# A change to a kernel

A Trainium2 kernel in Tile for eight cores. Each change is traced through the code before it is run; then its result is given, and at the end why.

## The inputs

From the reference program:

~~~python
kernel_name = 'mk_xattn_ffn_d1_seqx_r4_f4103c'
~~~

The reference program's inputs, by name, type and shape, before any split over the cores:

~~~text
x: bfloat16 [4, 512, 512]
ctx_512: bfloat16 [4, 512, 128]
L0_xattn_W_k: bfloat16 [128, 128]
L0_xattn_b_k: bfloat16 [128]
L0_xattn_ln_gamma: bfloat16 [512]
L0_xattn_ln_beta: bfloat16 [512]
L0_ffn_Wg: bfloat16 [8, 512]
L0_ffn_W1: bfloat16 [8, 352, 512]
L0_ffn_W2: bfloat16 [8, 352, 512]
L0_ffn_W3: bfloat16 [8, 512, 352]
~~~

## The kernel

This version passes the check below.

~~~python
from contextlib import ExitStack
import concourse.bass as bass
from concourse import mybir
from concourse.libnrt import (
    TRN2_NUM_CORES_PER_NODE,
    CoreAddress,
    get_dma_mask_from_physical,
    logical_to_physical_core_id,
)
from concourse.masks import make_identity
BF = mybir.dt.bfloat16
F32 = mybir.dt.float32
ALU = mybir.AluOpType
ACTF = mybir.ActivationFunctionType
AX = mybir.AxisListType
C = 48
NJ = C // 16
HS = [(0, 128), (128, 128), (256, 96)]
PARTS = [[(0, 512)], [(0, 256), (256, 512)]]
GROUP = [list(range(8))]
def input_shard_spec():
    return {
        "x": (("core_a", "core_b"), "hbm", None),
        "ctx_512": (("core_a", "core_b"), None, None),
    }
def kernel(tc, ins, outs):
    nc = tc.nc
    x, ctx = ins["x"], ins["ctx_512"]
    wk, gam, bet = ins["L0_xattn_W_k"], ins["L0_xattn_ln_gamma"], ins["L0_xattn_ln_beta"]
    wg, w1, w2, w3 = (ins["L0_ffn_" + n] for n in ("Wg", "W1", "W2", "W3"))
    out = outs[0]
    with tc.sbuf_pool(name="sb", bufs=1) as sb, ExitStack() as stack, tc.sbuf_pool(name="wk", bufs=2) as wp, \
            tc.psum_pool(name="ps", bufs=2) as ps:
        ctxn = sb.tile([128, 4, 128], BF, name="ctxn")
        nc.sync.dma_start(out=ctxn[:], in_=ctx[0].rearrange("(p c) d -> p c d", c=4))
        xin = sb.tile([128, 2, 512], BF, name="xin")
        xv = x[0].rearrange("(t p) d -> p t d", p=128)
        nc.scalar.dma_start(out=xin[:, 0], in_=xv[:, 0])
        wkn = sb.tile([128, 128], BF, name="wkn")
        nc.sync.dma_start(out=wkn[:], in_=wk[:, :])
        nc.scalar.preload_act_table_set("natural_log_exp_and_others")
        nc.sync.dma_start(out=xin[:, 1], in_=xv[:, 1])
        gb = sb.tile([128, 2, 512], BF, name="gb")
        nc.sync.dma_start(out=gb[:, 0], in_=gam[:].partition_broadcast(128))
        nc.sync.dma_start(out=gb[:, 1], in_=bet[:].partition_broadcast(128))
        wgn = sb.tile([8, 512], BF, name="wgn")
        nc.sync.dma_start(out=wgn[:], in_=wg[:, :])
        wr = [sb.tile([128, 3, 512], BF, name=f"wr{i}") for i in range(2)]
        w3r = sb.tile([128, 4, 352], BF, name="w3r")
        def load_expert(e, wr, w3r):
            one = bass.ds(e, 1)
            for i, w in enumerate((w1, w2)):
                nc.sync.dma_start(out=wr[i][:, 0:2], in_=w[one, 0:256].rearrange("e (i p) d -> p (e i) d", p=128))
                nc.sync.dma_start(out=wr[i][:96, 2], in_=w[one, 256:352].rearrange("e p d -> (e p) d"))
            nc.sync.dma_start(out=w3r[:], in_=w3[one].rearrange("e (k p) h -> p (e k) h", p=128))
        load_expert(nc.sync.partition_id(), wr, w3r)
        idb = sb.tile([128, 128], BF, name="idb")
        make_identity(nc, idb[:])
        mean = sb.tile([128, 128], BF, name="mean")
        nc.vector.memset(mean[:], 1.0 / 512)
        flag = sb.tile([1, 9], mybir.dt.int32, name="flag")
        wsrc = sb.tile([128, 512], BF, name="wsrc")
        nc.vector.memset(wsrc[:], 0.0)
        mhalf = sb.tile([128, 1], F32, name="mhalf")
        nc.gpsimd.memset(mhalf[:], -0.5)
        tri = sb.tile([128, 128], BF, name="tri")
        nc.gpsimd.memset(tri[:], 1.0)
        nc.gpsimd.affine_select(out=tri[:], in_=tri[:], compare_op=ALU.is_gt, fill=0.0, base=0,
                                pattern=[[1, 128]], channel_multiplier=-1)
        iota = sb.tile([128, C], BF, name="iota")
        nc.gpsimd.iota(iota[:], pattern=[[1, C]], base=1, channel_multiplier=0,
                       allow_small_or_imprecise_dtypes=True)
        def pst(shape, dt, tag):
            return ps.tile(shape, dt, tag=tag, name=tag)
        def copy(eng, dst, src):
            if eng is nc.scalar:
                eng.copy(dst, src)
            else:
                eng.tensor_copy(dst, src)
        cc = sb.tile([128, 4, 128], BF, name="cc")
        am = sb.tile([128, 128], BF, name="am")
        cT = sb.tile([128, 4, 128], BF, name="cT")
        bT = sb.tile([128, 4, 128], BF, name="bT")
        bTg = sb.tile([128, 4, 128], BF, name="bTg")
        wgh = sb.tile([128, 2, 4, 8], BF, name="wgh")
        xTs = [sb.tile([128, 4, 128], BF, name=f"xT{t}") for t in range(2)]
        def cp(row):
            return row.rearrange("q (p c) -> q c p", c=4)
        def warm(n, cols=256):
            w_ps = pst([128, 512], F32, "y")
            for _ in range(n):
                nc.tensor.matmul(w_ps[:, :cols], lhsT=mean[:], rhs=wsrc[:, :cols], start=True, stop=True)
        def x_t(t):
            xt_ps = pst([128, 4, 128], BF, "tp")
            for c in range(4):
                nc.tensor.transpose(xt_ps[:, c], xin[:, t, c::4], idb[:])
            nc.scalar.copy(xTs[t][:], xt_ps[:])
        def keys():
            cT_ps = pst([128, 4, 128], BF, "tp")
            for c in range(4):
                nc.tensor.transpose(cT_ps[:, c], ctxn[:, c], idb[:])
            mc_ps = pst([128, 1], F32, "y")
            for c in range(4):
                nc.tensor.matmul(mc_ps[:], lhsT=ctxn[:, c], rhs=mean[:, 0:1], start=(c == 0), stop=(c == 3))
            m_ps = pst([128, 128], F32, "y")
            for c in range(4):
                nc.tensor.matmul(m_ps[:], lhsT=mean[:], rhs=ctxn[:, c], start=(c == 0), stop=(c == 3))
            mc = sb.tile([128, 1], F32, name="mc")
            nc.vector.tensor_copy(mc[:], mc_ps[:])
            nc.vector.tensor_scalar(cT[:], cT_ps[:], mc[:], None, ALU.subtract)
            nc.vector.tensor_tensor(cc[:], ctxn[:], m_ps[:].unsqueeze(1).broadcast_to([128, 4, 128]), ALU.subtract)
            T0.bn()
            a_ps = pst([128, 128], F32, "y")
            nc.tensor.matmul(a_ps[:], lhsT=wkn[:], rhs=wkn[:], start=True, stop=True)
            nc.scalar.copy(am[:], a_ps[:])
            x_t(0)
            b_ps = pst([128, 512], F32, "b")
            nc.tensor.matmul(b_ps[:], lhsT=am[:], rhs=cT[:].rearrange("d c p -> d (c p)"), start=True, stop=True)
            router_t()
            bv = b_ps[:].rearrange("d (c p) -> d c p", c=4)
            nc.scalar.copy(bT[:], bv)
            nc.vector.tensor_mul(bTg[:], bv, cp(gb[:, 0]))
        wgr = sb.tile([128, 4, 8], BF, name="wgr")
        def router_t():
            wg_ps = pst([128, 4, 8], BF, "tp")
            for c in range(4):
                nc.tensor.transpose(wg_ps[:, c], wgn[:, c::4], idb[:8, :8])
            nc.vector.tensor_copy(wgr[:], wg_ps[:])
        def router_w():
            wm_ps = pst([128, 8], F32, "y")
            for c in range(4):
                nc.tensor.matmul(wm_ps[:], lhsT=mean[:], rhs=wgr[:, c], start=(c == 0), stop=(c == 3))
            wgc = sb.tile([128, 4, 8], F32, name="wgc")
            nc.vector.tensor_tensor(wgc[:], wgr[:], wm_ps[:].unsqueeze(1).broadcast_to([128, 4, 8]), ALU.subtract)
            nc.vector.tensor_copy(wgh[:, 0], wgc[:])
            nc.vector.tensor_tensor(wgh[:, 1], wgc[:], wgh[:, 0], ALU.subtract)
        xr = [sb.tile([128, 8, 4, C], BF, name=f"xr{t}") for t in range(2)]
        yr = [[sb.tile([128, NJ, d1 - d0], BF, name=f"yr{t}{i}") for i, (d0, d1) in enumerate(PARTS[t])]
              for t in range(2)]
        oall = [[sb.tile([128, 8, d1 - d0], BF, name=f"oall{t}{i}") for i, (d0, d1) in enumerate(PARTS[t])]
                for t in range(2)]
        for o in oall[0] + oall[1]:
            nc.gpsimd.memset(o[:].bitcast(F32), 0.0)
        cl = stack.enter_context(tc.collective(
            replica_groups=GROUP, sems=10, shared_outs=[b[:] for b in (*xr, *yr[0], *yr[1], *oall[0], *oall[1])]))
        eps2 = sb.tile([128, 1], F32, name="eps2")
        nc.vector.memset(eps2[:], 1e-5)
        def rsqrt(out, var, eps, eng):
            if eng is nc.scalar:
                nc.scalar.activation(out[:], var[:], ACTF.Ln, bias=eps)
                nc.scalar.activation(out[:], out[:], ACTF.Exp, scale=-0.5)
                return
            nc.gpsimd.tensor_scalar(out[:], var[:], eps, None, ALU.add)
            nc.gpsimd.tensor_tensor(out[:], out[:], mhalf[:], ALU.pow)
        class Tok:
            def __init__(self, t):
                self.t = t
                self.xT, self.xi = xTs[t], xin[:, t]
            def new(self, name, shape, dt=F32):
                setattr(self, name, sb.tile(shape, dt, name=f"{name}_{self.t}"))
                return getattr(self, name)
            def bn(self):
                st, mv = self.new("st", [128, 6]), self.new("mv", [128, 2])
                nc.vector.bn_stats(st[:], self.xi)
                nc.vector.bn_aggr(mv[:], st[:])
                nc.vector.tensor_scalar(self.new("eb", [128, 1])[:], mv[:, 1:2], 512e-6, 512e-6 * 1e-5,
                                        ALU.mult, ALU.add)
                nc.vector.tensor_scalar(self.new("nm2", [128, 1])[:], mv[:, 0:1], -1.0, -1.0 / 512,
                                        ALU.mult, ALU.add)
            def u(self):
                u_ps = pst([128, 128], F32, "y")
                for c in range(4):
                    nc.tensor.matmul(u_ps[:], lhsT=cc[:, c], rhs=self.xT[:, c], start=(c == 0), stop=(c == 3))
                nc.scalar.copy(self.new("us", [128, 128], BF)[:], u_ps[:])
            def s(self):
                self.s_ps, self.g_ps = pst([128, 512], F32, "a"), pst([128, 512], F32, "b")
                for dst, m in ((self.s_ps, bT), (self.g_ps, bTg)):
                    nc.tensor.matmul(dst[:], lhsT=self.us[:], rhs=m[:].rearrange("d c p -> d (c p)"),
                                     start=True, stop=True)
            def sx(self):
                sx_ps = pst([128, 8], F32, "y")
                for i in range(2):
                    for c in range(4):
                        nc.tensor.matmul(sx_ps[:], lhsT=self.xT[:, c], rhs=wgh[:, i, c],
                                         start=(i + c == 0), stop=(i + c == 4))
                nc.vector.tensor_copy(self.new("sxs", [128, 8])[:], sx_ps[:])
            def sq(self):
                junk, ssq = self.new("junk", [128, 512], BF), self.new("ssq", [128, 1])
                nc.scalar.activation(junk[:], self.s_ps[:], ACTF.Square, scale=512 ** -0.5, accum_out=ssq[:])
                rsqrt(self.new("rs", [128, 1]), ssq, self.eb[:], nc.scalar)
            def center(self):
                nc.gpsimd.tensor_scalar(self.new("xc", [128, 512])[:], self.xi, self.nm2[:], None, ALU.add)
            def z(self):
                nc.vector.scalar_tensor_tensor(self.new("zs", [128, 4, 128])[:],
                                               self.g_ps[:].rearrange("t (c p) -> t c p", c=4), self.rs[:],
                                               cp(gb[:, 1]), ALU.mult, ALU.add)
            def mx(self):
                nc.vector.tensor_reduce(self.new("nmx", [128, 1])[:], self.zs[:].rearrange("t c p -> t (c p)"),
                                        AX.X, ALU.max, negate=True)
            def ex(self):
                nc.scalar.activation(self.new("es", [128, 4, 128], BF)[:], self.zs[:], ACTF.Exp, bias=self.nmx[:],
                                     accum_out=self.new("den", [128, 1])[:])
            def et(self):
                self.et_ps = pst([128, 4, 128], BF, "tp")
                for c in range(4):
                    nc.tensor.transpose(self.et_ps[:, c], self.es[:, c], idb[:])
            def x1(self):
                ri = self.new("ri", [128, 1])
                nc.vector.reciprocal(ri[:], self.den[:])
                x1 = self.new("xs1", [128, 512])
                nc.vector.scalar_tensor_tensor(cp(x1[:]), self.es[:], ri[:], cp(self.xc[:]), ALU.mult, ALU.add)
            def se(self, eng):
                eT = self.new("eT", [128, 4, 128], BF)
                copy(eng, eT[:], self.et_ps[:])
                self.se_ps = pst([128, 8], F32, "y")
                for c in range(4):
                    nc.tensor.matmul(self.se_ps[:], lhsT=eT[:, c], rhs=wgh[:, 0, c], start=(c == 0), stop=(c == 3))
            def sq2(self, eng):
                ssq = self.new("ssq2", [128, 1])
                nc.scalar.activation(self.junk[:], self.xs1[:], ACTF.Square, scale=512 ** -0.5, accum_out=ssq[:])
                rsqrt(self.new("r2", [128, 1]), ssq, eps2[:], eng)
            def xn(self):
                xn = self.new("xns", [128, 512], BF)
                for k in (slice(0, 256), slice(256, 512)):
                    nc.scalar.mul(xn[:, k], self.xs1[:, k], self.r2[:])
            def sc(self):
                sc, m8, sel = self.new("scs", [128, 8]), self.new("m8", [128, 8]), self.new("sel", [128, 8], BF)
                nc.vector.scalar_tensor_tensor(sc[:], self.se_ps[:], self.ri[:], self.sxs[:], ALU.mult, ALU.add)
                nc.vector.max(m8[:], sc[:])
                nc.vector.tensor_scalar(sel[:], sc[:], m8[:, 1:2], None, ALU.is_ge)
                self.rk_ps = pst([128, 8], F32, "y")
                nc.tensor.matmul(self.rk_ps[:], lhsT=tri[:], rhs=sel[:], start=True, stop=True)
            def scm(self):
                nc.vector.tensor_scalar(self.new("scd", [128, 8])[:], self.scs[:], self.m8[:, 0:1], None, ALU.subtract)
            def p(self, eng):
                rp = self.new("rp", [128, 8])
                nc.vector.scalar_tensor_tensor(rp[:], self.rk_ps[:], 1.0, self.sel[:], ALU.add, ALU.mult)
                eng.tensor_tensor(self.new("P", [128, 8, C], BF)[:],
                                  iota[:].unsqueeze(1).broadcast_to([128, 8, C]),
                                  rp[:].unsqueeze(2).broadcast_to([128, 8, C]), ALU.is_equal)
            def ee(self):
                nc.scalar.activation(self.new("ees", [128, 8])[:], self.scd[:], ACTF.Exp, scale=self.r2[:])
            def d(self, ks, tags, engs):
                xs = self.xs if ks[0] else self.new("xs", [128, 8, 4, C], BF)
                for k, tag, eng in zip(ks, tags, engs):
                    d_ps = pst([128, 8, C], F32, tag)
                    nc.tensor.matmul(d_ps[:], lhsT=self.xns[:, k * 128:(k + 1) * 128], rhs=self.P[:],
                                     start=True, stop=True)
                    copy(eng, xs[:, :, k], d_ps[:])
                if ks[-1] < 3:
                    return
                recv, dst = cl.sems[self.t], xr[self.t]
                n = cl.remote_dma_broadcast_einops(dst[:], xs[:], remote_sem=recv, rearrange="R p S k c -> S p R k c")
                cl.wait_inc(recv, n, acquire=[dst[:]])
            def gate(self):
                wu, wsm, w = self.new("wu", [128, 8]), self.new("wsm", [128, 1]), self.new("w", [128, 8])
                nc.vector.scalar_tensor_tensor(wu[:], self.ees[:], 1.0, self.sel[:], ALU.mult, ALU.mult,
                                               accum_out=wsm[:])
                nc.vector.reciprocal(wsm[:], wsm[:])
                nc.vector.tensor_scalar(w[:], wu[:], wsm[:], 0.5, ALU.mult, ALU.mult)
            def pwm(self, eng):
                eng.tensor_tensor(self.new("pw", [128, NJ, 8, 16], BF)[:],
                                  self.P[:].rearrange("p e (j c) -> p j e c", j=NJ),
                                  self.w[:].unsqueeze(1).unsqueeze(3).broadcast_to([128, NJ, 8, 16]), ALU.mult)
            def gate_t(self, eng):
                pt_ps = pst([128, NJ, 128], BF, "tp")
                for j in range(NJ):
                    nc.tensor.transpose(pt_ps[:, j], self.pw[:, j].rearrange("p e c -> p (e c)"), idb[:])
                copy(eng, self.new("pwT", [128, NJ, 128], BF)[:], pt_ps[:])
        wT = [sb.tile([128, 4, 352], BF, name=f"wT{i}") for i in range(2)]
        w3T = sb.tile([128, 3, 512], BF, name="w3T")
        def w12(i, m, eng, wr=wr, wT=wT):
            h0, hs = HS[i]
            t_ps = pst([128, 4, 128], BF, "tp")
            for k in range(4):
                nc.tensor.transpose(t_ps[:, k, :hs], wr[m][:hs, i, k * 128:(k + 1) * 128], idb[:hs, :hs])
            copy(eng, wT[m][:, :, h0:h0 + hs], t_ps[:, :, :hs])
        def w3t(i, eng, w3r=w3r, w3T=w3T):
            h0, hs = HS[i]
            t_ps = pst([128, 4, 128], BF, "tp")
            for k in range(4):
                nc.tensor.transpose(t_ps[:hs, k], w3r[:, k, h0:h0 + hs], idb[:])
            copy(eng, w3T[:hs, i], t_ps[:hs].rearrange("p a b -> p (a b)"))
        def glu1(a, tmp):
            nc.scalar.activation(tmp[:, 0], a, ACTF.Tanh, scale=0.5)
            nc.vector.scalar_tensor_tensor(tmp[:, 1], tmp[:, 0], 1.0, a, ALU.add, ALU.mult)
        def glu2(out, b, tmp):
            nc.vector.tensor_mul(out, tmp[:, 1], b)
        def count():
            c_ps = pst([1, 16], F32, "y")
            for t in range(2):
                nc.tensor.matmul(c_ps[:, t * 8:(t + 1) * 8], lhsT=mean[:, 0:1], rhs=T[t].sel[:], start=True, stop=True)
            over = sb.tile([1, 16], F32, name="over")
            nc.vector.tensor_scalar(over[:], c_ps[:], C / 512, None, ALU.is_gt)
            nc.vector.tensor_tensor(flag[:, 1:9], over[:, 0:8], over[:, 8:16], ALU.max)
            nc.vector.tensor_reduce(flag[:, 0:1], over[:], AX.X, ALU.max)
        def overflow():
            with tc.If(any_over > 0):
                xT2 = sb.tile([128, 4, 2, 128], BF, name="xT2")
                wo = [sb.tile([128, 8], F32, name=f"wo{t}") for t in range(2)]
                for t in range(2):
                    nc.vector.scalar_tensor_tensor(wo[t][:], T[t].rp[:], C + 0.5, T[t].w[:], ALU.is_gt, ALU.mult)
                    x_ps = pst([128, 4, 128], BF, "tp")
                    for k in range(4):
                        nc.tensor.transpose(x_ps[:, k], T[t].xns[:, k * 128:(k + 1) * 128], idb[:])
                    nc.vector.tensor_copy(xT2[:, :, t], x_ps[:])
                wr2 = [sb.tile([128, 3, 512], BF, name=f"wr2{i}") for i in range(2)]
                w3r2 = sb.tile([128, 4, 352], BF, name="w3r2")
                wT2 = [sb.tile([128, 4, 352], BF, name=f"wT2{i}") for i in range(2)]
                w3T2 = sb.tile([128, 3, 512], BF, name="w3T2")
                hT2 = sb.tile([128, 3, 256], BF, name="hT2")
                sg2 = sb.tile([128, 2, 256], F32, name="sg2")
                with tc.For_i(0, 8, 1) as e:
                    with tc.If(nc.values_load(flag[0:1, bass.ds(e + 1, 1)], min_val=0, max_val=1) > 0):
                        load_expert(e, wr2, w3r2)
                        for i in range(3):
                            w12(i, 0, nc.scalar, wr2, wT2)
                            w12(i, 1, nc.vector, wr2, wT2)
                            w3t(i, nc.vector, w3r2, w3T2)
                        for i, (h0, hs) in enumerate(HS):
                            ab = pst([128, 512], F32, "a"), pst([128, 512], F32, "b")
                            for dst, m in zip(ab, wT2):
                                for k in range(4):
                                    nc.tensor.matmul(dst[:hs, :256], lhsT=m[:, k, h0:h0 + hs],
                                                     rhs=xT2[:, k].rearrange("p t c -> p (t c)"),
                                                     start=(k == 0), stop=(k == 3))
                            glu1(ab[0][:hs, :256], sg2[:hs])
                            glu2(hT2[:hs, i], ab[1][:hs, :256], sg2[:hs])
                        for t in range(2):
                            y_ps = pst([128, 512], F32, "y")
                            for i, (h0, hs) in enumerate(HS):
                                nc.tensor.matmul(y_ps[:], lhsT=hT2[:hs, i, t * 128:(t + 1) * 128], rhs=w3T2[:hs, i],
                                                 start=(i == 0), stop=(i == 2))
                            nc.vector.scalar_tensor_tensor(T[t].xs1[:], y_ps[:], wo[t][:, bass.ds(e, 1)], T[t].xs1[:],
                                                           ALU.mult, ALU.add)
        class Ffn:
            def __init__(self, t):
                self.t = t
                self.xv = xr[t][:].rearrange("p r k (j c) -> p k j r c", j=NJ)
                self.hT = sb.tile([128, 3, 8 * C], BF, name=f"hT{t}")
                self.ps, self.tmp = {}, {}
            def h(self, i, m):
                h0, hs = HS[i]
                ps = self.ps[i, m] = pst([128, 8 * C], F32, "ab"[m])
                for k in range(4):
                    nc.tensor.matmul(ps[:hs], lhsT=wT[m][:, k, h0:h0 + hs], rhs=self.xv[:, k],
                                     start=(k == 0), stop=(k == 3))
            def g1(self, i):
                hs = HS[i][1]
                tmp = self.tmp[i] = wp.tile([128, 2, 8 * C], F32, name="sg")
                glu1(self.ps[i, 0][:hs], tmp[:hs])
            def g2(self, i):
                hs = HS[i][1]
                glu2(self.hT[:hs, i], self.ps[i, 1][:hs], self.tmp[i][:hs])
            def g(self, i):
                self.g1(i)
                self.g2(i)
            def y(self, part, d0, d1, engs):
                ys = sb.tile([128, NJ, d1 - d0], BF, name=f"ys{self.t}{part}")
                tiles = {}
                def mm(j, i):
                    hs = HS[i][1]
                    nc.tensor.matmul(tiles[j][:, :d1 - d0], lhsT=self.hT[:hs, i, j * 128:(j + 1) * 128],
                                     rhs=w3T[:hs, i, d0:d1], start=(i == 0), stop=(i == 2))
                for js in ((0, 1), (2,)):
                    for j in js:
                        tiles[j] = pst([128, 512], F32, "y")
                        mm(j, 0)
                        mm(j, 1)
                    for j in js:
                        mm(j, 2)
                        copy(engs[j], ys[:, j], tiles[j][:, :d1 - d0])
                dst, recv = yr[self.t][part], cl.sems[2 + 2 * self.t + part]
                n = cl.remote_dma_broadcast_einops(
                    dst[:].rearrange_multi_partition("(r c) j d -> r c j d", c=16),
                    ys[:].rearrange_multi_partition("(s c) j d -> s c j d", c=16), remote_sem=recv,
                    rearrange="R S c j d -> S R c j d")
                cl.wait_inc(recv, n, acquire=[dst[:]])
        def gather(dst, src, recv):
            for arm in tc.SwitchCoreId([mybir.EngineType.Pool], n=TRN2_NUM_CORES_PER_NODE):
                chip = arm.logical - arm.logical % 8
                addr = [CoreAddress.from_physical(logical_to_physical_core_id(chip + r, arm.node_id_4))
                        for r in range(8)]
                phys = [logical_to_physical_core_id(chip + r, arm.node_id_4) for r in range(8)]
                me = arm.logical % 8
                cl.remote_dma(dst[:, me], src[:], remote_sem=recv, pid=addr[0].pnc, routing_id=addr[0].rid,
                              dma_engine_mask=get_dma_mask_from_physical(phys[me], phys[0]))
                if me == 0:
                    n = sum(bin(get_dma_mask_from_physical(p, phys[0])).count("1") for p in phys)
                    cl.wait_inc(recv, n, acquire=[dst[:]])
        def combine(t, part):
            d0, d1 = PARTS[t][part]
            f_ps = pst([128, 512], F32, "y")
            for j in range(NJ):
                nc.tensor.matmul(f_ps[:, :d1 - d0], lhsT=T[t].pwT[:, j], rhs=yr[t][part][:, j],
                                 start=(j == 0), stop=(j == NJ - 1))
            fo = sb.tile([128, d1 - d0], BF, name=f"fo{t}{part}")
            nc.vector.scalar_tensor_tensor(fo[:], f_ps[:, :d1 - d0], T[t].nm2[:], T[t].xs1[:, d0:d1],
                                           ALU.subtract, ALU.add)
            o = oall[t][part]
            gather(o, fo, cl.sems[6 + 2 * t + part])
            ov = out.rearrange("b (h t p) d -> t p (b h) d", h=2, t=2)[t]
            for r in (0, 4):
                nc.sync.dma_start(out=ov[:, r:r + 4, d0:d1], in_=o[:, r:r + 4])
        V, A = nc.vector, nc.scalar
        T0, T1 = T = [Tok(0), Tok(1)]
        F0, F1 = Ffn(0), Ffn(1)
        stack.enter_context(tc.manual_schedule(
            engines={mybir.EngineType.PE, mybir.EngineType.Activation, mybir.EngineType.DVE}))
        G = nc.gpsimd
        warm(8)
        keys()
        T0.u()
        x_t(1)
        router_w()
        T0.s()
        T0.sq()
        T1.u()
        T1.bn()
        T0.center()
        T0.z()
        w12(0, 0, A)
        w12(0, 1, A)
        T1.s()
        T0.mx()
        T0.sx()
        T1.sx()
        warm(5)
        T0.ex()
        T1.sq()
        T1.center()
        T0.et()
        warm(5)
        T0.x1()
        T0.se(V)
        warm(4)
        T0.sq2(A)
        T0.sc()
        warm(5)
        T0.xn()
        nc.scalar.preload_act_table_set("exp_and_others")
        T0.p(V)
        T1.z()
        T0.d((0, 1, 2, 3), "abab", (A, V, A, V))
        T1.mx()
        T0.scm()
        T0.ee()
        T1.ex()
        w12(1, 0, A)
        w12(1, 1, V)
        warm(8)
        T1.et()
        T1.x1()
        w12(2, 0, A)
        F0.h(0, 0)
        T1.se(V)
        T1.sq2(G)
        F0.h(0, 1)
        T1.sc()
        F0.g1(0)
        F0.h(1, 0)
        T1.xn()
        T1.p(V)
        F0.g2(0)
        w12(2, 1, V)
        F0.h(1, 1)
        F0.g1(1)
        T0.gate()
        T0.pwm(G)
        T1.d((0, 1), "yy", (A, A))
        F0.g2(1)
        F0.h(2, 0)
        T1.scm()
        T1.ee()
        T1.d((2, 3), "yy", (A, V))
        F0.g1(2)
        w3t(0, A)
        w3t(1, A)
        F0.h(2, 1)
        F0.g2(2)
        w3t(2, V)
        T1.gate()
        T1.pwm(G)
        count()
        T0.gate_t(V)
        F0.y(0, 0, 512, (A, V, A))
        any_over = nc.values_load(flag[0:1, 0:1], min_val=0, max_val=1)
        overflow()
        F1.h(0, 0)
        F1.h(0, 1)
        F1.g(0)
        F1.h(1, 0)
        F1.h(1, 1)
        F1.g(1)
        T1.gate_t(V)
        combine(0, 0)
        F1.h(2, 0)
        F1.h(2, 1)
        F1.g(2)
        F1.y(0, 0, 256, (A, V, A))
        F1.y(1, 256, 512, (A, V, A))
        combine(1, 0)
        combine(1, 1)
~~~

## The check

Each version is built for the chip and then run in the instruction-level simulator with its race detector on. The run must end, and the outputs must be finite and agree with the reference within bounds. A version can fail by a data race, a semaphore race, a deadlock, NaN or inf, wrong values, a read of memory that it has not written, or a refusal by the build. The simulator fills memory that was never written with NaN and refuses most reads of bytes that still belong to an earlier tile. Tile gives a tile its slot at its first write; tiles of one tag take their slots in the order in which the code first writes them, while other ready work may be reordered; a deadlock over slots is found when the kernel is built.

## Change 1, to the kernel above

~~~diff
--- before.py
+++ after.py
@@ -105,11 +105,10 @@
             m_ps = pst([128, 128], F32, "y")
             for c in range(4):
                 nc.tensor.matmul(m_ps[:], lhsT=mean[:], rhs=ctxn[:, c], start=(c == 0), stop=(c == 3))
-            mc = sb.tile([128, 1], F32, name="mc")
-            nc.vector.tensor_copy(mc[:], mc_ps[:])
-            nc.vector.tensor_scalar(cT[:], cT_ps[:], mc[:], None, ALU.subtract)
+            nc.vector.tensor_scalar(cT[:], cT_ps[:], mc_ps[:], None, ALU.subtract)
             nc.vector.tensor_tensor(cc[:], ctxn[:], m_ps[:].unsqueeze(1).broadcast_to([128, 4, 128]), ALU.subtract)
             T0.bn()
+            T0.stats()
             a_ps = pst([128, 128], F32, "y")
             nc.tensor.matmul(a_ps[:], lhsT=wkn[:], rhs=wkn[:], start=True, stop=True)
             nc.scalar.copy(am[:], a_ps[:])
@@ -142,7 +141,7 @@
         for o in oall[0] + oall[1]:
             nc.gpsimd.memset(o[:].bitcast(F32), 0.0)
         cl = stack.enter_context(tc.collective(
-            replica_groups=GROUP, sems=10, shared_outs=[b[:] for b in (*xr, *yr[0], *yr[1], *oall[0], *oall[1])]))
+            replica_groups=GROUP, sems=13, shared_outs=[b[:] for b in (*xr, *yr[0], *yr[1], *oall[0], *oall[1])]))
         eps2 = sb.tile([128, 1], F32, name="eps2")
         nc.vector.memset(eps2[:], 1e-5)
         def rsqrt(out, var, eps, eng):
@@ -162,6 +161,8 @@
             def bn(self):
                 st, mv = self.new("st", [128, 6]), self.new("mv", [128, 2])
                 nc.vector.bn_stats(st[:], self.xi)
+            def stats(self):
+                st, mv = self.st, self.mv
                 nc.vector.bn_aggr(mv[:], st[:])
                 nc.vector.tensor_scalar(self.new("eb", [128, 1])[:], mv[:, 1:2], 512e-6, 512e-6 * 1e-5,
                                         ALU.mult, ALU.add)
@@ -187,7 +188,8 @@
             def sq(self):
                 junk, ssq = self.new("junk", [128, 512], BF), self.new("ssq", [128, 1])
                 nc.scalar.activation(junk[:], self.s_ps[:], ACTF.Square, scale=512 ** -0.5, accum_out=ssq[:])
-                rsqrt(self.new("rs", [128, 1]), ssq, self.eb[:], nc.scalar)
+            def rsq(self):
+                rsqrt(self.new("rs", [128, 1]), self.ssq, self.eb[:], nc.scalar)
             def center(self):
                 nc.gpsimd.tensor_scalar(self.new("xc", [128, 512])[:], self.xi, self.nm2[:], None, ALU.add)
             def z(self):
@@ -287,7 +289,7 @@
         def glu2(out, b, tmp):
             nc.vector.tensor_mul(out, tmp[:, 1], b)
         def count():
-            c_ps = pst([1, 16], F32, "y")
+            c_ps = pst([1, 16], F32, "tp")
             for t in range(2):
                 nc.tensor.matmul(c_ps[:, t * 8:(t + 1) * 8], lhsT=mean[:, 0:1], rhs=T[t].sel[:], start=True, stop=True)
             over = sb.tile([1, 16], F32, name="over")
@@ -355,36 +357,37 @@
             def g(self, i):
                 self.g1(i)
                 self.g2(i)
-            def y(self, part, d0, d1, engs):
+            def y(self, part, d0, d1, engs, tags):
                 ys = sb.tile([128, NJ, d1 - d0], BF, name=f"ys{self.t}{part}")
                 tiles = {}
                 def mm(j, i):
                     hs = HS[i][1]
                     nc.tensor.matmul(tiles[j][:, :d1 - d0], lhsT=self.hT[:hs, i, j * 128:(j + 1) * 128],
                                      rhs=w3T[:hs, i, d0:d1], start=(i == 0), stop=(i == 2))
-                for js in ((0, 1), (2,)):
-                    for j in js:
-                        tiles[j] = pst([128, 512], F32, "y")
-                        mm(j, 0)
-                        mm(j, 1)
-                    for j in js:
-                        mm(j, 2)
-                        copy(engs[j], ys[:, j], tiles[j][:, :d1 - d0])
+                for j in range(NJ):
+                    tiles[j] = pst([128, 512], F32, tags[j])
+                    mm(j, 0)
+                    mm(j, 1)
+                for j in range(NJ):
+                    mm(j, 2)
+                    copy(engs[j], ys[:, j], tiles[j][:, :d1 - d0])
                 dst, recv = yr[self.t][part], cl.sems[2 + 2 * self.t + part]
                 n = cl.remote_dma_broadcast_einops(
                     dst[:].rearrange_multi_partition("(r c) j d -> r c j d", c=16),
                     ys[:].rearrange_multi_partition("(s c) j d -> s c j d", c=16), remote_sem=recv,
                     rearrange="R S c j d -> S R c j d")
                 cl.wait_inc(recv, n, acquire=[dst[:]])
-        def gather(dst, src, recv):
+        def gather(dst, src, recv, sent):
             for arm in tc.SwitchCoreId([mybir.EngineType.Pool], n=TRN2_NUM_CORES_PER_NODE):
                 chip = arm.logical - arm.logical % 8
                 addr = [CoreAddress.from_physical(logical_to_physical_core_id(chip + r, arm.node_id_4))
                         for r in range(8)]
                 phys = [logical_to_physical_core_id(chip + r, arm.node_id_4) for r in range(8)]
                 me = arm.logical % 8
-                cl.remote_dma(dst[:, me], src[:], remote_sem=recv, pid=addr[0].pnc, routing_id=addr[0].rid,
+                cl.remote_dma(dst[:, me], src[:], remote_sem=recv, local_sem=sent, pid=addr[0].pnc, routing_id=addr[0].rid,
                               dma_engine_mask=get_dma_mask_from_physical(phys[me], phys[0]))
+                own = bin(get_dma_mask_from_physical(phys[me], phys[0])).count("1")
+                cl.wait_inc(sent, own, acquire_for_writing=[src[:]], block_collective=True)
                 if me == 0:
                     n = sum(bin(get_dma_mask_from_physical(p, phys[0])).count("1") for p in phys)
                     cl.wait_inc(recv, n, acquire=[dst[:]])
@@ -398,10 +401,11 @@
             nc.vector.scalar_tensor_tensor(fo[:], f_ps[:, :d1 - d0], T[t].nm2[:], T[t].xs1[:, d0:d1],
                                            ALU.subtract, ALU.add)
             o = oall[t][part]
-            gather(o, fo, cl.sems[6 + 2 * t + part])
+            gather(o, fo, cl.sems[6 + 2 * t + part], cl.sems[10 + t + part])
             ov = out.rearrange("b (h t p) d -> t p (b h) d", h=2, t=2)[t]
-            for r in (0, 4):
-                nc.sync.dma_start(out=ov[:, r:r + 4, d0:d1], in_=o[:, r:r + 4])
+            n = 1 if t == 0 else 2
+            for r in range(0, 8, n):
+                nc.sync.dma_start(out=ov[:, r:r + n, d0:d1], in_=o[:, r:r + n])
         V, A = nc.vector, nc.scalar
         T0, T1 = T = [Tok(0), Tok(1)]
         F0, F1 = Ffn(0), Ffn(1)
@@ -415,6 +419,7 @@
         router_w()
         T0.s()
         T0.sq()
+        T0.rsq()
         T1.u()
         T1.bn()
         T0.center()
@@ -425,23 +430,25 @@
         T0.mx()
         T0.sx()
         T1.sx()
+        T1.stats()
         warm(5)
         T0.ex()
         T1.sq()
         T1.center()
         T0.et()
-        warm(5)
+        warm(4)
         T0.x1()
-        T0.se(V)
+        T0.se(A)
         warm(4)
         T0.sq2(A)
         T0.sc()
-        warm(5)
+        warm(4)
         T0.xn()
+        T1.rsq()
+        T0.p(V)
+        T0.d((0, 1, 2, 3), "abab", (A, V, A, V))
         nc.scalar.preload_act_table_set("exp_and_others")
-        T0.p(V)
         T1.z()
-        T0.d((0, 1, 2, 3), "abab", (A, V, A, V))
         T1.mx()
         T0.scm()
         T0.ee()
@@ -449,10 +456,10 @@
         w12(1, 0, A)
         w12(1, 1, V)
         warm(8)
+        F0.h(0, 0)
         T1.et()
         T1.x1()
         w12(2, 0, A)
-        F0.h(0, 0)
         T1.se(V)
         T1.sq2(G)
         F0.h(0, 1)
@@ -470,20 +477,20 @@
         T1.d((0, 1), "yy", (A, A))
         F0.g2(1)
         F0.h(2, 0)
+        w3t(0, V)
+        F0.g1(2)
+        T1.d((2, 3), "yy", (A, A))
         T1.scm()
         T1.ee()
-        T1.d((2, 3), "yy", (A, V))
-        F0.g1(2)
-        w3t(0, A)
         w3t(1, A)
         F0.h(2, 1)
+        w3t(2, V)
         F0.g2(2)
-        w3t(2, V)
         T1.gate()
         T1.pwm(G)
         count()
-        T0.gate_t(V)
-        F0.y(0, 0, 512, (A, V, A))
+        T0.gate_t(A)
+        F0.y(0, 0, 512, (A, V, A), "yyb")
         any_over = nc.values_load(flag[0:1, 0:1], min_val=0, max_val=1)
         overflow()
         F1.h(0, 0)
@@ -491,13 +498,13 @@
         F1.g(0)
         F1.h(1, 0)
         F1.h(1, 1)
+        T1.gate_t(A)
         F1.g(1)
-        T1.gate_t(V)
         combine(0, 0)
         F1.h(2, 0)
         F1.h(2, 1)
         F1.g(2)
-        F1.y(0, 0, 256, (A, V, A))
-        F1.y(1, 256, 512, (A, V, A))
+        F1.y(0, 0, 256, (A, V, A), "yya")
+        F1.y(1, 256, 512, (A, V, A), "bab")
         combine(1, 0)
         combine(1, 1)
~~~

### Trace

1. Hunks, in order.
- `keys`: `mc` is dropped and `mc_ps` (PSUM, tag "y") becomes the pointer scalar; `T0.stats()` is added.
- `tc.collective`: `sems` goes from 10 to 13.
- `bn` is split into `bn` and `stats` (`st`, `mv`, `eb`, `nm2`); `sq` is split into `sq` and `rsq` (`ssq`, `rs`).
- `count`: `c_ps` moves from tag "y" to "tp".
- `Ffn.y`: `tags` argument, three tiles open together.
- `gather`: `local_sem=sent`, `own`, and a new `wait_inc`.
- `combine`: passes `cl.sems[10 + t + part]`; output stores are split into 8 or 4.
- Call list: `rsq`/`stats` calls, shorter warms, `T0.se(A)`, `T0.p`/`T0.d` ahead of `T1.z`, `F0.h(0, 0)` ahead of `T1.et`, `w3t`, `T1.d` and `gate_t` moved or put on other engines, new tags for `y`.

2. `nc.vector.tensor_scalar(cT[:], cT_ps[:], mc_ps[:], None, ALU.subtract)`. Are two PSUM operands legal here? The Trainium skill's PSUM page limits VectorE to one PSUM tensor input and says that pointer scalars do not count. `mc_ps` is `[128, 1]` F32, `cT_ps` is the single tensor, and both start at partition 0. The output is SBUF, so the narrow-write rule for PSUM is not involved. `mc_ps` and `m_ps` fill both "y" slots. `a_ps` is the next "y" tile and needs `mc_ps` released. Its last reader is this `tensor_scalar`, earlier in the code. Legal and ordered.

3. `st, mv = self.st, self.mv`: `new` does `setattr`, so both exist once `bn` has run. T0: `bn` then `stats` in `keys`, ahead of `T0.rsq` (reads `eb`) and `T0.center` (reads `nm2`). T1: `T1.bn()`, later `T1.stats()` after `T1.sx()`, then `T1.center()`, which reads `nm2`. `T1.rsq()` comes later and reads `eb` and `self.ssq`, which `T1.sq()` wrote. `T1.z` reads `rs` after `T1.rsq()`. `combine` reads `nm2` last. Every name is made and written before its first read.

4. Activation tables: `T1.rsq()` issues Ln and Exp. It stands before `nc.scalar.preload_act_table_set("exp_and_others")`, which moved below `T0.d`. After the preload the scalar engine runs Exp, Square, Tanh, copies and the `nc.scalar.mul` of `T1.xn()`. `T1.sq2(G)` takes its power on gpsimd, so no Ln follows the switch.

5. Tag "b" around `T0.d`. PE, ACT and DVE keep code order. "b" has two slots. `b_ps` takes S0. `T0.g_ps` takes S1. `T1.g_ps` takes S0 after `bT` and `bTg` have read `b_ps`. The reader of `T1.g_ps` is `T1.z()`, now after `T0.d((0, 1, 2, 3), "abab", (A, V, A, V))`. k=1 wants a "b" slot: S1 is free because `T0.z` has read `T0.g_ps`. k=3 wants another while `T1.g_ps` still holds S0. Does PE wait for `T1.z`, which sits behind the k=3 copy on DVE? That would be a cycle if slots were handed out in strict rotation. Tile allocates from a free pool, with one release per tile after all its accessors. The k=1 tile is released by its DVE copy `xs[:, :, 1]`, which precedes k=3 in code, so k=3 takes S1. DVE then runs `T0.p`, copy 1, copy 3, `T1.z`, with nothing pointing backwards. The cost is a serialised pair of copies. This rests on the free pool.

6. Tag "a" in the same call: `T0.s_ps` and `T1.s_ps` were both read by `sq` calls ahead of `T0.d`, so k=0 and k=2 each find a slot. `F0.h(0, 0)` next takes "a" after the k=0 copy.

7. Tag "y" through the middle. `T0.se` takes one, `warm(4)` one (released after its matmuls), `rk_ps` one once that slot is free, and `warm(4)` takes the one that `sc` freed from `se_ps`. `T0.p` reads `rk_ps`. `warm(8)`, `T1.se` and `T1.sc` follow, then `T1.d` with "yy" after `T1.p` has read T1's `rk_ps`. The second "yy" pair waits for ACT copies already issued. No reader lies behind a needed write.

8. `F0.h(0, 0)` before `T1.et`: PE stalls on the arrival of `xr[0]`. That arrival needs every core's `T0.d` send, which comes earlier on each core and depends on nothing of T1's `et`. `wT[0]` rows for i=0 come from `w12(0, 0, A)`, earlier. No cross-core circle.

9. `w3t(0, V)`, `F0.g1(2)`, `T1.d((2, 3), ...)`: `F0.g1(2)` reads `ps[2, 0]`, written by `F0.h(2, 0)` just above. Its "sg" tile is the third of two slots and reuses that of i=0, read by `F0.g2(0)`. `F0.h(2, 1)` takes "b" from h(0,1), freed by `F0.g2(0)`. `T1.scm` and `T1.ee` still precede `T1.gate`. `w3t(2, V)` precedes `F0.y`.

10. `c_ps` in "tp": predecessors are `w3t(1)` and `w3t(2)`, whose copies are earlier. It is F32 `[1, 16]`, 64 bytes, inside one bank. Two `start=True` matmuls share the bank; the second clears bits, not data, and neither group continues, so the sums stand. `gate_t(A)` then takes a "tp" slot; an ACT copy from PSUM to bf16 SBUF is legal.

11. `Ffn.y`, all three tiles held until the second loop.
- `F0.y`, "yyb": the "y" slots are free after the `T1.d` copies; "b" reuses h(1,1)'s, read by `F0.g2(1)`.
- `F1.y(0)`, "yya": the "y" slots are free once `combine(0, 0)` has read `f_ps`; "a" is F1's h(1,0) slot, read in `F1.g(1)`.
- `F1.y(1)`, "bab": two "b" and one "a", freed by `F1.g(1)` and `F1.g(2)`.
No call asks for three of one tag. Each open accumulation has its own bank: `start` at i=0, additions at i=1 and 2. So no `first_mm` clears another group's bits. `tiles[j]` is copied after `mm(j, 2)`.

12. `gather` semaphores. `10 + t + part` gives 10 for (0,0), 11 for (1,0), 12 for (1,1): distinct and below 13. Receives use 6, 8, 9; `y` uses 2, 4, 5; `d` uses 0, 1. No `sent` value is shared, so no wait can be met by another transfer's increments. Is `own` the right count? It is the bit count of the mask given to that same `remote_dma`. The receive total `n` counts one increment per mask bit, so a sender's half by the same unit is `own`. How `local_sem` increments is not printed; nothing shown contradicts one per engine. Each arm issues one send and one wait, so every core meets its own. `fo` is not rewritten afterwards.

13. Output stores: t=0 gives r = 0..7 with n=1; t=1 gives 0, 2, 4, 6 with n=2. Both cover all eight slices, without overlap, and read `o` after the acquire of `dst`. On the other cores `o` keeps its memset zeros, so nothing is unwritten.

14. `T1.gate_t(A)` before `F1.g(1)`: `pw` was produced by the `T1.pwm(G)` call earlier, and "tp" is free after T0's `gate_t`. `combine(1, *)` reads `pwT` later. SBUF only loses `mc`.

15. Weighing: no fault was found. The riskiest new access is the k=3 "b" tile of `T0.d` while `T1.g_ps` is live; `copy(eng, xs[:, :, k], d_ps[:])` for k=1 frees the slot it needs. Next is the count on `sent`, matched by the mask passed to `remote_dma`. The forecast is a pass.

Verdict before the run: it passes the check (chance of passing: 84 in 100).

### Result

The version passed the check.

## Why change 1 passed

A near version failed with a semaphore race:

~~~text
concourse.bass_interp.WorkerRaceCondition: Worker process crashed during simulation: 2 (exit code 1), 3 (exit code 1), 4 (exit code 1), 5 (exit code 1), 6 (exit code 1), 7 (exit code 1), 8 (exit code 1)
Worker 2 raised bass_rust.SemaphoreRace: Pool (I-2821) clears semaphore 111:collective_10_88 from 16 to 0 but is not ordered after these increments of it, which may then land after it:
Pool (I-831) (incremented it to 16)
(The other workers' errors are in this exception's `raised`, and on stderr.)
~~~

From that version to this one:

~~~diff
--- before.py
+++ after.py
@@ -387,4 +387,6 @@
                 cl.remote_dma(dst[:, me], src[:], remote_sem=recv, local_sem=sent, pid=addr[0].pnc, routing_id=addr[0].rid,
                               dma_engine_mask=get_dma_mask_from_physical(phys[me], phys[0]))
+                own = bin(get_dma_mask_from_physical(phys[me], phys[0])).count("1")
+                cl.wait_inc(sent, own, acquire_for_writing=[src[:]], block_collective=True)
                 if me == 0:
                     n = sum(bin(get_dma_mask_from_physical(p, phys[0])).count("1") for p in phys)
~~~

The easiest place to break was `gather`. The change adds `local_sem=sent` on slots `cl.sems[10 + t + part]`, and the message shows the collective's semaphore 10 being cleared later. A count raised by a send must be ordered before that clear.

`cl.wait_inc(sent, own, acquire_for_writing=[src[:]], block_collective=True)` does that: with `block_collective=True` it runs as a Pool wait in each arm, and every announced count is waited for at the end of the kernel.

The near version kept the send but lacked the `own` and `wait_inc` lines, so no wait covered `sent`. The message fits: Pool (I-2821) clears `collective_10` from 16 to 0, unordered after Pool (I-831), which raised it to 16. I-831 is likely the `remote_dma` of `combine(0, 0)`, whose slot is 10. Worker 1 is not among those listed; it is likely the core with `me == 0`, the only one whose arm has a `wait_inc` on `recv`, for a total that includes its own send.

The deciding rule is the message's: a clear must be ordered after each increment. The builder's settled behaviour says what `wait_inc` orders.

The kernel before the change passed no `local_sem` in `gather`, so it had no such count to clear. The pass also shows that `own` agrees with the increments in the simulator; a run on a chip was not run.

The trace in hindsight. The forecast was right. Step 12 decided it: distinct slots 10, 11 and 12 below 13, `own` taken from the same mask as the send, one send and one wait in each arm. It never asked what happens to `sent` at the clear, which is what the near version's message shows the wait to be for. Its unit, one increment per mask bit, rested on lines not printed; the pass settles that the count is met. Step 5 rested on the free pool for the k=3 "b" tile of `T0.d`; the clean build settles it for this order.

To carry over. When a change gives a `remote_dma` a `local_sem`, check that every arm that sends also announces or waits for that count, with a count taken from that send's own engine mask, so that the later clear is ordered after the increments.
